# A change to a kernel

A Trainium2 kernel in raw Bass. Each change is traced through the code before it is run; then its result is given, and at the end why.

## The inputs

From the reference program:

~~~python
kernel_name = 'mk_conv_preact_d2_conv_nchw256_718ce3'
~~~

The reference program's inputs, by name, type and shape:

~~~text
x: float32 [4, 256, 64, 64]
L0_conv_w_off: float32 [27, 256, 3, 3]
L0_conv_b_off: float32 [27]
L0_conv_w_conv: float32 [256, 256, 3, 3]
L1_conv_w1: float32 [256, 256, 3, 3]
L1_conv_gamma1: float32 [256]
L1_conv_beta1: float32 [256]
L1_conv_w2: float32 [256, 256, 3, 3]
L1_conv_gamma2: float32 [256]
L1_conv_beta2: float32 [256]
~~~

## The kernel

This version passes the check below. Parts that the changes do not touch are left out, as marked.

~~~python
def build(nc, x, w_off, b_off, w_conv, w1, w2, bn_params, ident, group_avg, sel_hl, base, out):
    import concourse.bass as bass
    from concourse import mybir
    from contextlib import ExitStack
    F32, F32R, I32 = mybir.dt.float32, mybir.dt.float32r, mybir.dt.int32
    ALU, ACT, AX = mybir.AluOpType, mybir.ActivationFunctionType, mybir.AxisListType
    ds = bass.ds
    NB, C, H, W = 4, 256, 64, 64
    CT = C // 128
    TAPS = 9
    RC = 8
    PX = RC * W
    NR = H // RC
    NCH = NB * NR
    PT = PX // 128
# ... lines 16 to 20 left out
    tbl = [nc.dram_tensor(f"pixel_pairs{b}", (PAIR_ROWS, XP, 2, C), F32).ap() for b in range(NB)]
# ... lines 22 to 32 left out
    def need(eng, s, v):
        if not isinstance(v, int) or v > 0:
            eng.wait_ge(s, v)
# ... lines 36 to 41 left out
    def sb(stack, n, shape, dt=F32):
        return stack.enter_context(nc.sbuf_tensor(n, shape, dt))
    def ps(stack, n, shape, dt=F32):
        return stack.enter_context(nc.psum_tensor(n, shape, dt))
    with outer, names:
        qw = sb(outer, "qw", [128, CT, TAPS, C], F32R)
        bn1_stats = sb(outer, "bn1_stats", [128, CT, NCH, 6])
        po = sb(outer, "po", [128, 2, 2, CT, 10, W + 2], F32R)
        po_flat = po[:].rearrange("p q s t h w -> p (q s t h w)")
# ... lines 51 to 53 left out
        class Chunk:
            def __init__(self, b, r, r_half, p, first, last):
                self.b, self.r, self.p, self.first, self.last = b, r, p, first, last
                self.n, self.half = b * NR + r, b * (NR // 2) + r_half
                self.top = 1 if first else 0
                self.rows = 10 - (1 if first else 0) - (1 if last else 0)
                self.y0 = r * RC - (0 if first else 1)
# ... lines 61 to 73 left out
            for r in range(NR - peeled, NR):
                emit(r, r // 2, r % 2, False, r == NR - 1)
        one = ExitStack()
        with one:
# ... lines 78 to 89 stand in the diff
            posi = sb(one, "posi", [128, PT * 18], I32)
            mk = sb(one, "mk", [128, 2, PT * TAPS])
            quad = sb(one, "quad", [128, NR, NG], I32)
            wts = sb(one, "wts", [128, NR, 3 * NG])
            quad_c = sb(one, "quad_c", [128, 2, NG], I32)
            wts_c = sb(one, "wts_c", [128, 2, 3 * NG])
            xx = sb(one, "xx", [128, 4, CT, PX])
            xres, xz = xx[:, 0], xx[:, 3]
            V = xx[:, 1:3].rearrange("p t c x -> p t (c x)").rearrange("p t (j i w) -> p t j i w", j=4, w=W)
            x1c = sb(one, "x1c", [128, CT, PX])
# ... lines 100 to 106 stand in the diff
            st1 = sb(one, "st1", [128, CT, NR, 6])
            mv = sb(one, "mv", [128, CT, 2])
            gm = sb(one, "gm", [128, CT, 2])
            gsq = sb(one, "gsq", [128, CT])
# ... lines 111 to 117 left out
            pause = sb(one, "pause", [128, 2 * TAPS])
            scj = sb(one, "scj", [128, CT])
            bij = sb(one, "bij", [128, CT])
            psA = ps(one, "psA", [128, 512])
            psX = ps(one, "psX", [128, 512])
            psT = ps(one, "psT", [128, CT, PX])
            psD = ps(one, "psD", [128, CT, PX])
            psF = ps(one, "psF", [128, CT, PX])
            ps_yT, ps_om = psX[:, 0:C], psX[:, 256:256 + PT * 27]
            ps_gn0 = psX[:, 384:384 + 2 * CT]
            ps_gn1 = psX[:, 392:392 + 2 * CT]
# ... lines 129 to 134 stand in the diff
            w1_part = [xx[:, 1 + i].rearrange("p t x -> p (t x)")[:, 0:3 * C] for i in range(2)]
            pj = pl[:].rearrange("p q t r w -> p (q t r w)")[:, 0:2 * CT * 10 * (W + 2)].rearrange("p (q t h w) -> p q t h w", q=2, t=CT, h=10)
# ... lines 137 to 143 stand in the diff
            jt_posi = h1_flat[:, 936:936 + PT * 18].bitcast(I32)
            stage2 = G[:, 0:5, :].rearrange("p s c -> p (s c)")[:, 0:NW]
            above2 = G[:, 5:10, :].rearrange("p s c -> p (s c)")[:, 0:NW]
            raw_off = x1c[:].rearrange("p t x -> p (t x)")[:, 0:CT * TAPS * 27].rearrange(
                "p (t k j) -> p t k j", t=CT, k=TAPS)
# ... lines 149 to 159 left out
            s_gnst, s_gnmm, s_gnv, s_gnsq, s_gnok = sem("gn_moments"), sem("gn_group_sums"), sem("gn_var"), sem("gn_sqrt"), sem("gn_ready")
# ... lines 161 to 170 left out
            j_omc, j_om, j_sig, j_ix, j_idx = sem("j_om_evacuated"), sem("j_om_turned"), sem("j_om_ready"), sem("j_index_step"), sem("j_index_ready")
            o_load = [sem(f"o_x_loaded{i}") for i in range(2)]
            o_y, o_hi, o_split, o_conv = sem("o_y_ready"), sem("o_hi_ready"), sem("o_split_ready"), sem("o_conv_done")
            o_tr, o_yt, o_tw = sem("o_y_transposed"), sem("o_yT_ready"), sem("o_table_written")
            o_omc, o_om, o_sig, o_ix, o_idx = sem("o_om_evacuated"), sem("o_om_turned"), sem("o_om_ready"), sem("o_index_step"), sem("o_index_ready")
# ... lines 176 to 190 left out
            def schedule(eng, emit):
                for s in range(0, NB + 1):
                    def at(r, rh, p, first, last):
                        now = [Chunk(b, r, rh, p, first, last) if 0 <= b < NB else None for b in (s + 2, s + 1, s, s - 1)]
                        if last:
# ... lines 196 to 199 left out
                        f, before = now[3], None
                        if f and first and s > 1:
                            before = Chunk(s - 2, NR - 1, NR // 2 - 1, 1, False, True)
                        elif f and not first and s < NB:
# ... lines 204 to 211 stand in the diff
                return pl_b if s == NB and f.p else pl
            def acc_of(s, oc):
                return psD if s == NB and oc else psF
            def f_planes_step(f):
# ... lines 216 to 229 left out
            def _(sp):
                for dst, src in ((idn[:], ident), (gavg[:], group_avg)):
                    sp.dma_start(dst, src).then_inc(s_small, 16)
                for r in range(NR):
                    sp.dma_start(x_all[:, :, r * PX:(r + 1) * PX], rows_of(x, 0, r * RC, RC)).then_inc(h_load[r], 16)
                for dst, src in ((raw_off, w_off.rearrange("(t c) k j -> c t k j", c=128)), (selhl[:], sel_hl),
                                 (base_s[:].rearrange("p r i -> p (r i)"), base.rearrange("p r i -> p (r i)")), (gb[:], bn_params)):
                    sp.dma_start(dst, src).then_inc(s_const, 16)
                sp.wait_ge(s_zero, 2)
                sp.dma_start(boff[0:27, :], b_off.rearrange("(a o) -> a o", o=1)).then_inc(s_const, 16)
# ... lines 240 to 245 left out
                def load_z(z):
                    hold(sp, z_stat, z.n + CREDIT)
                    sp.dma_start(xz, rows_of(x, z.b, z.r * RC, RC)).then_inc(z_load[z.p], 16)
                def load_hz(r):
                    if r >= 4:
                        sp.wait_ge(z_stat, NR + CREDIT + r - 3)
                    sp.dma_start(xx[:, r % 4], rows_of(x, 1, r * RC, RC)).then_inc(hz_load[r % 4], 16)
# ... lines 253 to 261 left out
                def store_x1(b, r, n):
                    hold(sp, d_x1, n + 1 + CREDIT)
                    sp.dma_start(rows_of(x1_d, b, r * RC, RC), x1c[:]).then_inc(d_store, 16)
# ... lines 265 to 281 left out
                def write_table(b, r, src, done):
                    for h in range(2):
                        for up in range(2):
                            dst = tbl[b][ds(r * RC + h + 1 - up, PT, step=2), 1:1 + W, up, :]
                            sp.dma_start(dst.rearrange("t x c -> x t c"), src[64 * h:64 * h + 64, :, :]).then_inc(done, 16)
# ... lines 287 to 305 left out
                def emit(s, z, o, d, f, o2, f2, j, j2, fp, jp):
                    if z:
                        load_z(z)
                    if d:
                        hold(sp, d_x1, d.n + CREDIT)
                        sp.dma_start(xres, rows_of(x, d.b, d.r * RC, RC)).then_inc(d_xl[d.p], 16)
# ... lines 312 to 343 left out
                    for c in (fp, f if s == NB else None):
                        if c:
                            hold(sp, f_h, CT * (c.n + 1) + CREDIT)
                            sp.dma_start(rows_of(h1_d, c.b, c.r * RC, RC), h1c[:]).then_inc(f_store, 16)
# ... lines 348 to 359 left out
            def _(pool):
                pool.memset(ones[:], 1.0).then_inc(s_zero, 1)
                pool.memset(boff[:], 0.0).then_inc(s_zero, 1)
                pool.memset(xf[:], 0.0).then_inc(s_zero, 1)
                pool.memset(po[:].bitcast(F32), 0.0).then_inc(s_zero, 1)
                pool.memset(pl[:].bitcast(F32), 0.0).then_inc(s_zero, 1)
                pool.memset(eps_t[:], EPS).then_inc(s_zero, 1)
                def w2_ternary():
# ... lines 368 to 370 left out
                    pool.tensor_scalar(stage2, stage2, wall[:, 3:4], wall[:, 5:6], ALU.subtract, ALU.is_lt).then_inc(s_w2, 1)
                    pool.wait_ge(s_w2, 1)
                    pool.tensor_tensor(above2, above2, stage2, ALU.subtract).then_inc(s_w2, 1)
# ... lines 374 to 378 left out
                    pool.tensor_tensor(minus, both, g[1], ALU.subtract)
# ... lines 380 to 383 left out
                def emit(s, z, o, d, f, o2, f2, j, j2, fp, jp):
# ... lines 385 to 398 left out
                    hold(pool, d_tr, TAPS * (d.n - 1) + CREDIT)
                    pool.tensor_copy(quad_c[:, d.p, :], quad[:, ds(d.r, 1), :].rearrange("p r i -> p (r i)")).then_inc(d_qpick, 1)
                    hold(pool, d_qpick, d.n + 1)
                    for i in range(NG):
                        if i % PT == RING % PT:
                            hold(pool, d_tr, TAPS * d.n + (i - RING) // PT + 1 + CREDIT)
# ... lines 405 to 407 left out
                schedule(pool, emit)
            @block.scalar
            def _(act):
                act.wait_ge(s_zero, 6)
# ... lines 412 to 423 stand in the diff
                    act.activation(jt_om.rearrange("p t j -> p (t j)"), ps_jom, ACT.Copy).then_inc(j_sig, 1)
                    act.activation(jt_mk[:, 0, :].rearrange("p (t k) -> p t k", t=PT),
                                   ps_jom.rearrange("p (t j) -> p t j", t=PT)[:, :, 18:27], ACT.Sigmoid).then_inc(j_sig, 1)
                def jt_normalise(j):
                    act.wait_ge(j_load[j.p], 16 * j.half)
                    for t in range(CT):
                        v = xf[:, j.p, t, j.top:j.top + j.rows, :]
                        i = act.activation(v, v, ACT.Identity, bias=bij[:, t:t + 1], scale=scj[:, t:t + 1])
                    i.then_inc(j_y, 1)
                def head():
                    group_sqrt((0, 0))
                    act.wait_ge(s_gnok, 1)
                    def y_rows(r):
                        for t in range(CT):
                            v = x_all[:, t, r * PX:(r + 1) * PX]
                            i = act.activation(v, v, ACT.Identity, bias=bij[:, t:t + 1], scale=scj[:, t:t + 1])
                        i.then_inc(h_y, 1)
                    def turned(r):
                        for u in range(2):
# ... lines 443 to 445 left out
                            act.activation(yt_ring[r % 4][:, 2 * u:2 * u + 2, :].rearrange("p t c -> p (t c)"), psT[:, u, :], ACT.Copy).then_inc(h_yt, 1)
# ... lines 447 to 459 left out
                def om_turned(o):
                    act.wait_ge(o_om, o.n + 1)
                    need(act, o_idx, o.n)
                    act.activation(om[:].rearrange("p t j -> p (t j)"), ps_om, ACT.Copy).then_inc(o_sig, 1)
# ... lines 464 to 473 left out
                def emit(s, z, o, d, f, o2, f2, j, j2, fp, jp):
                    for k in range(TAPS):
                        if d and k > 0:
                            st_evac(d, k - 1)
                        if d:
                            if k == 0:
                                act.wait_ge(d_pick, d.n + 1)
                            for t in range(PT):
# ... lines 482 to 484 left out
                                act.activation(g, g, ACT.Copy, scale=wts_c[:, d.p, i:i + 1]).then_inc(d_scaled, 1)
# ... lines 486 to 489 left out
                        if o and 1 <= k < 1 + PT:
# ... lines 491 to 493 left out
                            act.activation(pixel_major(d, o)[:, k - 1, :], ps_yT, ACT.Copy).then_inc(o_yt, 1)
# ... lines 495 to 537 left out
                def st_evac(d, k):
                    need(act, d_tr, TAPS * d.n + k + 1 + CREDIT)
                    need(act, d_conv, TAPS * d.n + k - 2)
                    act.activation(ST[:, k % 3], psT[:], ACT.Copy).then_inc(d_st, 1)
                def planes_hi(s, f):
                    act.wait_ge(f_v, f.n + 1 + CREDIT)
                    act.wait_ge(f_conv, 4 * (f.n if s < NB or f.first else f.n - 1) + FC)
                    for t in range(CT):
                        i = act.activation(planes_of(s, f)[:, 0, t, :, 1:W + 1], V[:, t].rearrange("p j i w -> p (j i) w"), ACT.Copy)
                    i.then_inc(f_hi, 1)
                def h1_begin(s, f, oc):
                    act.wait_ge(f_conv, 4 * f.n + 2 * oc + 1 + FC)
                    act.wait_ge(f_store, 16 * f.n + CREDIT)
                    need(act, f_stat, CT * f.n)
                    act.activation(h1c[:, oc].rearrange("p (i y w) -> p y i w", y=2, w=W)[:, 0],
                                   acc_of(s, oc)[:, 0, 0:256].rearrange("p (i w) -> p i w", w=W), ACT.Copy).then_inc(f_begin, 1)
                def split_hi(o):
# ... lines 555 to 557 left out
                    for t in range(CT):
                        i = act.activation(po[:, o.p, 0, t, rows, 1:W + 1], xo[:, o.p, t, rows, :], ACT.Copy)
# ... lines 560 to 563 left out
                act.sem_inc(o_yt, PT * NR)
                act.sem_inc(o_omc, NR)
# ... lines 566 to 569 left out
            def _(dve):
                count = [0]
                def step(ins):
                    ins.then_inc(s_init, 1)
                    count[0] += 1
                    dve.wait_ge(s_init, count[0])
                for free in (f_v, f_h, o_split, d_x1, d_mac, z_stat):
                    dve.sem_inc(free, CREDIT)
                for done in (o_split, o_idx, z_stat):
                    dve.sem_inc(done, NR)
                dve.sem_inc(o_ix, IXS * NR)
# ... lines 581 to 589 stand in the diff
                    dve.tensor_reduce(wst[:, 1, part:part + 1], raw, AX.X, ALU.max)
                    return dve.tensor_reduce(wst[:, 2, part:part + 1], raw, AX.X, ALU.min)
                def weight_sums_ready(parts):
                    for m, op in enumerate((ALU.add, ALU.max, ALU.min)):
                        ins = dve.tensor_reduce(wst[:, m, 6:7], wst[:, m, 0:parts], AX.X, op)
                    step(ins)
                    dve.tensor_scalar(wst[:, 2, 6:7], wst[:, 2, 6:7], -1.0, None, ALU.mult).then_inc(s_wtr, 1)
                def weight_extremes(m):
                    dve.wait_ge(s_wrd, 2 * m + 1)
                    step(dve.tensor_reduce(wmm[:, 0:1], ps_w_row[m], AX.X, ALU.max))
                    dve.tensor_scalar(wmm[:, 1:3], idn[0:2, 0:2], wmm[:, 0:1], None, ALU.mult).then_inc(s_wtr, 1)
                def weight_limits(m):
                    dve.wait_ge(s_wrd, 2 * m + 2)
                    step(dve.tensor_copy(wall[:, 0:3], ps_w[m]))
                    step(dve.tensor_scalar(wall[:, 3:4], wall[:, 0:1], 1.0 / (C * C * TAPS), None, ALU.mult))
                    step(dve.tensor_tensor(wall[:, 1:2], wall[:, 1:2], wall[:, 3:4], ALU.subtract))
                    step(dve.scalar_tensor_tensor(wall[:, 2:3], wall[:, 2:3], -1.0, wall[:, 3:4], ALU.mult, ALU.subtract))
                    step(dve.tensor_tensor(wall[:, 4:5], wall[:, 1:2], wall[:, 2:3], ALU.subtract))
                    step(dve.tensor_scalar(wall[:, 4:5], wall[:, 4:5], 1.0 / 3.0, None, ALU.mult))
                    step(dve.tensor_tensor(wall[:, 5:6], wall[:, 2:3], wall[:, 4:5], ALU.add))
                    step(dve.tensor_tensor(wall[:, 6:7], wall[:, 1:2], wall[:, 4:5], ALU.subtract))
                def compare_w1(part):
                    t, y = part // 3, part % 3
                    raw, q = w1_part[part % 2], qw[:, t, 3 * y:3 * y + 3, :].rearrange("p k o -> p (k o)")
                    dve.tensor_scalar(q, raw, wall[:, 3:4], wall[:, 6:7], ALU.subtract, ALU.is_gt)
                    step(dve.tensor_scalar(raw, raw, wall[:, 3:4], wall[:, 5:6], ALU.subtract, ALU.is_lt))
                    dve.tensor_tensor(q, q.bitcast(F32), raw, ALU.subtract).then_inc(s_w1p, 1)
                def winograd_w1():
                    for t in range(CT):
# ... lines 619 to 621 left out
                        step(dve.tensor_scalar(mid, q[1].bitcast(F32), 0.5, None, ALU.mult))
                        dve.scalar_tensor_tensor(wino[:, t].rearrange("p k o -> p (k o)"), both, 0.5, mid, ALU.mult, ALU.subtract)
                        step(dve.scalar_tensor_tensor(q[1], both, 0.5, mid, ALU.mult, ALU.add))
                    dve.sem_inc(s_tern, 1)
                GS = 5
                def norm_moments(norm, stats):
                    c = NORMS.index(norm)
                    for t in range(CT):
                        ins = dve.bn_aggr(mv[:, t, :], stats[:, t].rearrange("p r s -> p (r s)"))
                    ins.then_inc(s_gsum, 1)
# ... lines 632 to 636 left out
                def norm_variance(norm):
# ... lines 638 to 643 left out
                    dve.tensor_tensor(gsq[:], gm[:, :, 1], gsq[:], ALU.subtract).then_inc(s_gch, 1)
                    dve.wait_ge(s_gch, GS * c + 4)
                    dve.tensor_scalar(gsq[:], gsq[:], 0.0, None, ALU.max).then_inc(s_gnv, 1)
                def norm_scale(norm, scale, bias):
                    c = NORMS.index(norm)
                    dve.wait_ge(s_gnsq, c + 1)
                    dve.reciprocal(scale, gsq[:]).then_inc(s_gch, 1)
                    dve.wait_ge(s_gch, GS * c + 5)
                    dve.scalar_tensor_tensor(bias, gm[:, :, 0], -1.0, scale, ALU.mult, ALU.mult).then_inc(s_gnok, 1)
# ... lines 653 to 682 left out
                def h1_rows(s, f, oc):
                    dve.wait_ge(f_begin, CT * f.n + oc + 1)
                    dve.wait_ge(f_conv, 4 * f.n + 2 * oc + 2 + FC)
                    acc = acc_of(s, oc)
# ... lines 687 to 691 left out
                    dve.wait_ge(f_part, CT * f.n + oc + 1)
                    dve.tensor_tensor(both, both, acc[:, :, 256:512].rearrange("p b (i w) -> p b i w", w=W), ALU.add).then_inc(f_h, 1)
                    dve.wait_ge(f_h, CT * f.n + oc + 1 + CREDIT)
                    dve.bn_stats(bn1_stats[:, oc, ds(f.n, 1), :].rearrange("p r s -> p (r s)"), h1c[:, oc, :]).then_inc(f_stat, 1)
                def finish_deform(b, r, n, p, half):
                    dve.wait_ge(d_conv, TAPS * (n + 1))
# ... lines 698 to 709 left out
                def indices(o, part, om, pos, posi, mk, sig, ix, idx):
                    c0 = [IXS * o.n + (IX0 if part else 0)]
                    def go(ins):
                        ins.then_inc(ix, 1)
# ... lines 714 to 737 left out
                    for q in range(2):
                        ins = dve.tensor_tensor(kt(w3[:, 1 + q, :]), yx(P, 1 - q), yx(Lf, 1 - q), ALU.mult)
# ... lines 740 to 767 left out
                def head():
# ... lines 769 to 777 left out
                    j0, j1 = Chunk(0, 0, 0, 0, True, False), Chunk(0, 1, 0, 1, False, False)
# ... lines 779 to 801 left out
                def emit(s, z, o, d, f, o2, f2, j, j2, fp, jp):
# ... lines 803 to 809 left out
                    for k in range(TAPS):
# ... lines 811 to 850 left out
                        if s == NB - 1 and k in (1, 3, 5) and (d.is_row(4) or d.is_row(5)):
                            part = k // 2 + (3 if d.is_row(5) else 0)
                            dve.wait_ge(s_w2l, 48 if d.is_row(4) else 96)
                            weight_sums(part, w2_part[k // 2]).then_inc(s_w2p, 1)
# ... lines 855 to 869 left out
                        if s == 0 and k == 3:
                            for r, p0, loaded in ((0, 0, 32), (3, 2, 64), (4, 4, 96)):
                                if d.is_row(r):
                                    dve.wait_ge(s_w1, loaded)
                                    for part in (p0, p0 + 1):
                                        weight_sums(part, w1_part[part % 2]).then_inc(s_w1p, 1)
# ... lines 876 to 902 left out
            def _(pe):
# ... lines 904 to 908 left out
                    pe.wait_ge(s_wtr, 2 * m + 2)
                    pe.matmul(ps_w[m][:, 0:1], ones[:], wst[:, 0, 6:7], start=True, stop=True)
                    pe.matmul(ps_w[m][:, 1:3], ones[0:2, :], wmm[:, 1:3], start=True, stop=True).then_inc(s_wrd, 1)
                def group_sums(norm):
# ... lines 913 to 926 stand in the diff
                    if bank == 0:
                        if oc == 0:
                            if s == 1 and f.first:
                                pe.wait_ge(s_tern, 1)
                            pe.wait_ge(f_split, f.n + 1)
                        pe.wait_ge(f_h, CT * f.n + CREDIT + (oc if s < NB else 0 if oc or f.first else -1))
                    for half, j in enumerate(((1, 0), (2, 3))[bank]):
                        for dx in range(3):
                            for t in range(CT):
                                w = wino[:, t, dx] if j == 2 else qw[:, t, (0, 3, None, 6)[j] + dx]
                                for part in range(2):
                                    ins = pe.matmul(acc[:, bank, half * 256:half * 256 + 256].rearrange("p (h w) -> p h w", w=W),
                                                    w[:, oc * 128:(oc + 1) * 128], p[:, part, t, 4 * j:4 * j + 4, dx:dx + W],
                                                    start=(dx == 0 and t == 0 and part == 0),
                                                    stop=(dx == 2 and t == CT - 1 and part == 1))
                    ins.then_inc(f_conv, 1)
                def deform_tap(d, k):
                    pe.wait_ge(d_st, TAPS * d.n + k + 1)
                    if k == 0:
                        need(pe, d_x1, d.n + CREDIT)
                    for oc in range(CT):
                        for t in range(CT):
                            ins = pe.matmul(psD[:, oc, :], wconv[:, t, k, oc * 128:(oc + 1) * 128], ST[:, k % 3, t, :],
                                            start=(k == 0 and t == 0), stop=(k == TAPS - 1 and t == CT - 1))
                    ins.then_inc(d_conv, 1)
                def turn_om(o):
                    pe.wait_ge(o_omc, o.n + 1)
# ... lines 954 to 970 stand in the diff
                    need(pe, j_sig, 2 * j.n)
                    for t in range(PT):
                        ins = pe.matmul(ps_jom[:, t * 27:(t + 1) * 27], jt_om_c[:, t * 128:(t + 1) * 128], selhl[:], start=True, stop=True)
                    ins.then_inc(j_om, 1)
                def head():
                    j0, j1 = Chunk(0, 0, 0, 0, True, False), Chunk(0, 1, 0, 1, False, False)
                    def turn(r):
                        pe.wait_ge(h_y, r + 1)
                        for u in range(2):
                            if r > 0:
                                pe.wait_ge(h_yt, 2 * (r - 1) + u + 1)
                            for m in range(2):
                                for c in range(CT):
                                    ins = pe.transpose(psT[:, u, (2 * m + c) * 128:(2 * m + c + 1) * 128],
                                                       x_all[:, c, r * PX + (2 * u + m) * 128:r * PX + (2 * u + m + 1) * 128], idn[:])
                            ins.then_inc(h_turn, 1)
                    group_sums((0, 0))
                    for r in range(3):
                        turn(r)
# ... lines 990 to 1003 stand in the diff
                        pe.wait_ge(s_wconv, 16)
                        pe.wait_ge(h_yt, 2 * NR)
                    if s == 0 and d.is_row(5):
                        pe.wait_ge(s_wtr, 2)
# ... lines 1008 to 1013 left out
                    for k in range(TAPS):
                        if f and f.first and k == 1:
                            if o:
                                pe.wait_ge(o_yt, PT * o.n + 1)
                            group_sums((1, f.b))
                            if o:
                                pe.wait_ge(s_gnv, NORMS.index((1, f.b)) + 1)
                        if z and z.last and k == 5:
                            if o:
                                pe.wait_ge(o_yt, PT * (o.n + 1))
                            group_sums((0, z.b))
                        if d:
                            need(pe, d_scaled, NG * d.n + PT * (k + 1) + CREDIT)
                            need(pe, d_st, TAPS * d.n + k)
                            for t in range(PT):
                                for c in range(CT):
                                    ins = pe.transpose(psT[:, c, t * 128:(t + 1) * 128],
                                                       G[:, (PT * k + t) % RING, c * 128:(c + 1) * 128], idn[:])
                            ins.then_inc(d_tr, 1)
# ... lines 1033 to 1047 stand in the diff
                                pe.wait_ge(o_yt, PT * (o.n + 1))
                                if z and z.last:
                                    pe.wait_ge(s_gnv, NORMS.index((0, z.b)) + 1)
                                turn_om(o)
                            if k == 0:
                                need(pe, o_sig, 2 * o.n)
                            if k < PT:
                                need(pe, o_yt, PT * o.n + k)
                                for c in range(CT):
                                    ins = pe.transpose(ps_yT[:, c * 128:(c + 1) * 128],
                                                       xo[:, o.p, c, 1 + 2 * k:3 + 2 * k, :].rearrange("p h w -> p (h w)"), idn[:])
                                ins.then_inc(o_tr, 1)
                        if s == 0 and k == 7 and (d.is_row(4) or d.is_row(5)):
                            pe.wait_ge(o_omc, o.n + 1)
# ... lines 1062 to 1065 left out
                        for oc, bank in (F_UNITS_FIRST if f.first else F_UNITS).get(k, []) if f else []:
                            if k == 0:
                                if fp:
                                    f_unit(s - 1 if f.first else s, fp, oc, bank)
                            elif d:
                                f_unit(s, f, oc, bank)
                    if f and not d:
                        for oc in range(CT):
                            for bank in range(2):
                                f_unit(s, f, oc, bank)
                    if d:
                        deform_tap(d, TAPS - 1)
# ... lines 1078 to 1087 left out
        with two, names2:
# ... lines 1089 to 1161 left out
            def _(pool):
                for side in (0, W + 1):
                    for pieces in (lent, own):
                        ins = pool.memset(pieces[:, :, :, side:side + 1].bitcast(F32), 0.0)
                ins.then_inc(g_zero, 1)
# ... lines 1167 to 1175 left out
            def _(act):
                act.wait_ge(g_ag, 1)
                act.activation(sq[:], sq[:], ACT.Sqrt, bias=eps_t[:, 0:1]).then_inc(g_sq, 1)
                act.wait_ge(g_bn, 1)
                act.wait_ge(g_zero, 1)
                def emit(c):
                    act.wait_ge(g_load[c.p], 16 * (c.half + 1))
                    rows = slice(c.top, c.top + c.rows)
                    for t in range(CT):
                        i = act.activation(xg[:, c.p, t, rows, :], xg[:, c.p, t, rows, :], ACT.Relu,
                                           bias=bias_b[:, 0, t:t + 1], scale=scale_b[:, 0, t:t + 1])
# ... lines 1187 to 1194 left out
                act.activation(sq[:], sq[:], ACT.Sqrt, bias=eps_t[:, 0:1]).then_inc(g_sq, 1)
                act.wait_ge(g_bn, 2)
                with act.Fori(0, NEU // ESLOTS) as j:
                    def relu1(v):
                        act.wait_ge(e_lh[v], 32 * (j + 1))
                        act.wait_ge(e_mac, ESLOTS * j + v - 1 + CR)
                        for t in range(CT):
                            act.activation(ps_r1[:, v % 2, t], h1w[v][t], ACT.Relu,
                                           bias=bias_b[:, 0, t:t + 1], scale=scale_b[:, 0, t:t + 1]).then_inc(e_r1, 1)
# ... lines 1204 to 1215 left out
            def _(dve):
                def batch_norm(m, stats):
# ... lines 1218 to 1229 left out
                    dve.tensor_tensor(bias_b[:, m, :], gb[:, 2 * m + 1, :], bias_b[:, m, :], ALU.subtract).then_inc(g_bn, 1)
# ... lines 1231 to 1241 left out
                def rows_out(c):
                    dve.wait_ge(g_conv, c.n + 1 + CR)
                    dst = h2[:, :, ds(c.n * PX, PX)].rearrange("p t (i y w) -> p t i y w", y=2, w=W)
# ... lines 1245 to 1252 left out
                    dve.tensor_tensor(odd, odd, m[3], ALU.subtract).then_inc(g_h, 1)
# ... lines 1254 to 1294 left out
            def _(pe):
                def emit(c):
                    pe.wait_ge(g_split, c.n + 1 + CR)
                    pe.wait_ge(g_h, c.n - 1 + CR)
                    for j in range(PLANES):
                        for oc in range(CT):
                            for dx in range(3):
                                for t in range(CT):
                                    w = wino[:, t, dx] if j == 2 else qw[:, t, (0, 3, None, 6)[j] + dx]
                                    for part in range(2):
                                        i = pe.matmul(psG[:, c.p, oc, j, :].rearrange("p (h w) -> p h w", h=RP), w[:, oc * 128:(oc + 1) * 128],
                                                      pg(c.p, part, t)[:, RP * j:RP * (j + 1), dx:dx + W],
                                                      start=(dx == 0 and t == 0 and part == 0),
                                                      stop=(dx == 2 and t == CT - 1 and part == 1))
# ... lines 1309 to 1311 left out
def kernel(x, L0_conv_w_off, L0_conv_b_off, L0_conv_w_conv, L1_conv_w1, L1_conv_gamma1, L1_conv_beta1,
           L1_conv_w2, L1_conv_gamma2, L1_conv_beta2):
    import numpy as np
    import concourse.bacc as bacc
    from concourse import mybir
    from concourse.bass_utils import run_bass_kernel_spmd as run
    def by_input(w):
        w = np.asarray(w)
# ... lines 1320 to 1328 stand in the diff
    params = np.stack([np.asarray(v) for v in (L1_conv_gamma1, L1_conv_beta1, L1_conv_gamma2, L1_conv_beta2)])
    params = np.ascontiguousarray(params.reshape(4, 2, 128).transpose(2, 0, 1))
    ins = {"x": np.asarray(x), "w_off": by_input(L0_conv_w_off), "b_off": np.asarray(L0_conv_b_off),
           "w_conv": by_input(L0_conv_w_conv), "w1": by_input(L1_conv_w1), "w2": by_input(L1_conv_w2),
           "bn_params": params, "ident": eye, "group_avg": group, "sel_hl": sel, "base": grid}
    nc = bacc.Bacc("TRN2", target_bir_lowering=False, num_devices=1)
    args = [nc.dram_tensor(f"in_{n}", a.shape, mybir.dt.from_np(a.dtype), kind="ExternalInput").ap() for n, a in ins.items()]
    args.append(nc.dram_tensor("out", (4, 256, 64, 64), mybir.dt.float32, kind="ExternalOutput").ap())
    build(nc, *args)
    r = run(nc, [{f"in_{n}": a for n, a in ins.items()}], core_ids=[0])
    return r.results[0]["out"]
~~~

## The check

Each version is built for the chip and then run in the instruction-level simulator with its race detector on. The run must end, and the outputs must be finite and agree with the reference within bounds. A version can fail by a data race, a semaphore race, a deadlock, NaN or inf, wrong values, a read of memory that it has not written, or a refusal by the build. The simulator fills memory that was never written with NaN and refuses most reads of bytes that still belong to an earlier tile.

## Change 1, to the kernel above

~~~diff
--- before.py
+++ after.py
@@ -78,12 +78,12 @@
             G = sb(one, "G", [128, RING, 4 * C])
             ST = sb(one, "ST", [128, 3, CT, PX])
             wconv = sb(one, "wconv", [128, CT, TAPS, C])
-            woff = sb(one, "woff", [128, CT, TAPS, 64], F32R)
+            woff = sb(one, "woff", [128, CT, 3, 3, 64], F32R)
             xo = sb(one, "xo", [128, 2, CT, 10, W])
             xf = sb(one, "xf", [128, 2, CT, 10, W])
             pl = sb(one, "pl", [128, 2, CT, 16, W + 2], F32R)
             yT = sb(one, "yT", [128, PT, C])
-            om_c = sb(one, "om_c", [64, PX])
+            om_c = sb(one, "om_c", [128, PX])
             om = sb(one, "om", [128, PT, 27])
             base_s = sb(one, "base_s", [128, NR, PT * 18])
             pos = sb(one, "pos", [128, 3, PT * 18])
@@ -100,7 +100,7 @@
             h1c = sb(one, "h1c", [128, CT, PX])
             idn = sb(one, "idn", [128, 128])
             gavg = sb(one, "gavg", [128, 128])
-            selhl = sb(one, "selhl", [64, 27])
+            selhl = sb(one, "selhl", [128, 27])
             boff = sb(one, "boff", [64, 1])
             ones = sb(one, "ones", [128, 128])
             st0 = sb(one, "st0", [128, CT, NR, 6])
@@ -129,6 +129,7 @@
             ps_w_row = [psA[0:2, 0:128], psA[0:2, 0:128]]
             ps_w = [psA[:, 256:259], psA[:, 256:259]]
             ps_jom = psF[:, 1, 0:PT * 27]
+            ps_corner, ps_jcorner = psX[:, 400:400 + W], psF[:, 1, 128:128 + W]
             HW = NW // CT
             x_all = G[:].rearrange("p s c -> p (s c)")[:, 0:CT * H * W].rearrange("p (t x) -> p t x", t=CT)
             g_flat = G[:].rearrange("p s c -> p (s c)")
@@ -137,7 +138,7 @@
             pl_b = po_flat[:, 0:2 * CT * 16 * (W + 2)].rearrange("p (q t r w) -> p q t r w", q=2, t=CT, r=16)
             yt_ring = [ST[:, i].rearrange("p t x -> p (t x)").rearrange("p (t c) -> p t c", t=PT) for i in range(3)] + [yT]
             h1_flat = h1c[:].rearrange("p t x -> p (t x)")
-            jt_om_c = h1_flat[0:64, 0:PX]
+            jt_om_c = h1_flat[:, 0:PX]
             jt_om = h1_flat[:, PX:PX + PT * 27].rearrange("p (t j) -> p t j", t=PT)
             jt_pos = h1_flat[:, 640:640 + 3 * PT * 18].rearrange("p (i x) -> p i x", i=3)
             jt_mk = h1_flat[:, 864:864 + 2 * PT * TAPS].rearrange("p (i x) -> p i x", i=2)
@@ -204,8 +205,10 @@
                             before = f.before()
                         emit(s, *now, *then, *just[0:2], before, just[2])
                     walk(eng, at, 3 if 0 < s < NB - 1 else 5)
-            J_TAPS = {5: [0, 1], 6: [2, 3], 7: [4, 5], 8: [6, 7, 8]}
-            O_TAPS = {0: [0], 1: [1, 2], 2: [3, 4], 3: [5, 6], 4: [7, 8]}
+            PAIR, THIRD, CORNER = (0, 4, 5), (1, 2, 3), 6
+            OFF_UNITS = range(CORNER + 1)
+            J_UNITS = {5: [0, 1], 6: [2, 3], 7: [4], 8: [5, 6]}
+            O_UNITS = {0: [0], 1: [1], 2: [2, 3], 3: [4], 4: [5, 6]}
             F_UNITS = {0: [(1, 1)], 5: [(0, 0)], 6: [(0, 1)], 8: [(1, 0)]}
             F_UNITS_FIRST = {0: [(1, 1)], 6: [(0, 0), (0, 1)], 8: [(1, 0)]}
             def planes_of(s, f):
@@ -412,12 +415,16 @@
                 def group_sqrt(norm):
                     act.wait_ge(s_gnv, NORMS.index(norm) + 1)
                     act.activation(gsq[:], gsq[:], ACT.Sqrt, bias=eps_t[:, 0:1]).then_inc(s_gnsq, 1)
+                def off_evac(dst, acc, corner):
+                    act.activation(dst[0:64, :], acc[0:64, :], ACT.Identity, bias=boff[:, 0:1], scale=1.0)
+                    act.activation(dst[64:128, 0:PX - W], acc[64:128, W:PX], ACT.Copy)
+                    return act.activation(dst[64:128, PX - W:PX], corner[64:128, :], ACT.Copy)
                 def om_evac(o):
                     act.wait_ge(o_conv, o.n + 1 + CREDIT)
-                    act.activation(om_c[:], psA[0:64, :], ACT.Identity, bias=boff[:, 0:1], scale=1.0).then_inc(o_omc, 1)
+                    off_evac(om_c[:], psA[:], ps_corner).then_inc(o_omc, 1)
                 def jt_om_evac(j):
                     act.wait_ge(j_conv, j.n + 1)
-                    act.activation(jt_om_c, psF[0:64, 0, :], ACT.Identity, bias=boff[:, 0:1], scale=1.0).then_inc(j_omc, 1)
+                    off_evac(jt_om_c, psF[:, 0, :], ps_jcorner).then_inc(j_omc, 1)
                 def jt_om_turned(j):
                     act.wait_ge(j_om, j.n + 1)
                     need(act, j_idx, j.n)
@@ -581,9 +588,12 @@
                 step(dve.memset(woff[:].bitcast(F32), 0.0))
                 def offset_weights():
                     dve.wait_ge(s_const, 80)
-                    step(dve.tensor_copy(woff[:, :, :, 0:27], raw_off))
-                    for t in range(CT):
-                        i = dve.tensor_tensor(woff[:, t, :, 32:59], raw_off[:, t], woff[:, t, :, 0:27].bitcast(F32), ALU.subtract)
+                    by_dx = [raw_off[:, t].rearrange("p (y x) j -> p x y j", y=3) for t in range(CT)]
+                    for t in range(CT):
+                        i = dve.tensor_copy(woff[:, t, :, :, 0:27], by_dx[t])
+                    step(i)
+                    for t in range(CT):
+                        i = dve.tensor_tensor(woff[:, t, :, :, 32:59], by_dx[t], woff[:, t, :, :, 0:27].bitcast(F32), ALU.subtract)
                     i.then_inc(s_woff, 1)
                 def weight_sums(part, raw):
                     dve.tensor_reduce(wst[:, 0, part:part + 1], raw, AX.X, ALU.add)
@@ -913,14 +923,21 @@
                     pe.wait_ge(s_gnst, NORMS.index(norm) + 1)
                     pe.matmul(ps_gn1 if norm[0] else ps_gn0, gavg[:], mv[:].rearrange("p k m -> p (k m)"),
                               start=True, stop=True).then_inc(s_gnmm, 1)
-                def conv_tap(c, pad, w, acc, tap, first, last, m):
-                    dy, dx = tap // 3, tap % 3
-                    for oc in range(acc.shape[1]):
-                        for t in range(CT):
-                            for part in range(2):
-                                ins = pe.matmul(acc[:, oc, :].rearrange("p (h w) -> p h w", h=RC), w[:, t, tap, oc * m:(oc + 1) * m],
-                                                pad[:, c.p, part, t, dy:dy + RC, dx:dx + W],
-                                                start=(first and t == 0 and part == 0), stop=(last and t == CT - 1 and part == 1))
+                def off_unit(pad, acc, corner, unit):
+                    dx = unit - 3 if unit in (4, 5) else unit - 1 if unit in THIRD else 0
+                    for t in range(CT):
+                        for part in range(2):
+                            begin, end = t == 0 and part == 0, t == CT - 1 and part == 1
+                            if unit in PAIR:
+                                ins = pe.matmul(acc.rearrange("p (h w) -> p h w", h=RC), woff[:, t, dx, 0:2, :].rearrange("p y m -> p (y m)"),
+                                                pad[:, part, t, 0:RC, dx:dx + W], start=(dx == 0 and begin), stop=(dx == 2 and end))
+                            elif unit in THIRD:
+                                ins = pe.matmul(acc[0:64, :].rearrange("p (h w) -> p h w", h=RC), woff[:, t, dx, 2, :],
+                                                pad[:, part, t, 2:2 + RC, dx:dx + W], start=False, stop=False)
+                            else:
+                                for x in range(3):
+                                    ins = pe.matmul(corner, woff[:, t, x, 0:2, :].rearrange("p y m -> p (y m)"),
+                                                    pad[:, part, t, RC, x:x + W], start=(x == 0 and begin), stop=(x == 2 and end))
                     return ins
                 def f_unit(s, f, oc, bank):
                     acc, p = acc_of(s, oc), planes_of(s, f)
@@ -954,17 +971,14 @@
                     for t in range(PT):
                         ins = pe.matmul(ps_om[:, t * 27:(t + 1) * 27], om_c[:, t * 128:(t + 1) * 128], selhl[:], start=True, stop=True)
                     ins.then_inc(o_om, 1)
-                def jt_conv(j, tap):
-                    if tap == 0:
+                def jt_conv(j, unit):
+                    if unit == 0:
                         pe.wait_ge(j_split, j.n + 1)
                         need(pe, j_omc, j.n)
-                    dy, dx = tap // 3, tap % 3
-                    for t in range(CT):
-                        for part in range(2):
-                            ins = pe.matmul(psF[0:64, 0, :].rearrange("p (h w) -> p h w", h=RC), woff[:, t, tap, :],
-                                            pj[:, part, t, dy:dy + RC, dx:dx + W],
-                                            start=(tap == 0 and t == 0 and part == 0), stop=(tap == TAPS - 1 and t == CT - 1 and part == 1))
-                    if tap == TAPS - 1:
+                    if unit == CORNER:
+                        need(pe, j_sig, 2 * j.n)
+                    ins = off_unit(pj, psF[:, 0, :], ps_jcorner, unit)
+                    if unit == CORNER:
                         ins.then_inc(j_conv, 1)
                 def jt_turn_om(j):
                     pe.wait_ge(j_omc, j.n + 1)
@@ -990,14 +1004,14 @@
                     pe.wait_ge(s_woff, 1)
                     pe.wait_ge(s_const, 80)
                     for r in range(3, 6):
-                        for tap in range(3 * (r - 3), 3 * (r - 2)):
-                            jt_conv(j0, tap)
+                        for unit in OFF_UNITS[3 * (r - 3):3 * (r - 2)]:
+                            jt_conv(j0, unit)
                         turn(r)
                     turn(6)
                     jt_turn_om(j0)
                     turn(7)
-                    for tap in range(TAPS):
-                        jt_conv(j1, tap)
+                    for unit in OFF_UNITS:
+                        jt_conv(j1, unit)
                     group_sums((0, 1))
                 def emit(s, z, o, d, f, o2, f2, j, j2, fp, jp):
                     if s == 0 and d.first:
@@ -1033,15 +1047,17 @@
                             if k > 0:
                                 deform_tap(d, k - 1)
                         if o:
-                            for tap in O_TAPS.get(k, []):
-                                if tap == 0:
+                            for unit in O_UNITS.get(k, []):
+                                if unit == 0:
                                     pe.wait_ge(o_split, o.n + 1 + CREDIT)
                                     need(pe, o_omc, o.n)
-                                ins = conv_tap(o, po, woff, psA[0:64, :].rearrange("p (o x) -> p o x", o=1), tap, tap == 0, tap == TAPS - 1, 64)
-                                if tap == TAPS - 1:
+                                if unit == CORNER:
+                                    need(pe, o_yt, PT * (o.n + 1))
+                                ins = off_unit(po[:, o.p], psA[:], ps_corner, unit)
+                                if unit == CORNER:
                                     ins.then_inc(o_conv, 1)
-                            for tap in J_TAPS.get(k, []) if j else []:
-                                jt_conv(j, tap)
+                            for unit in J_UNITS.get(k, []) if j else []:
+                                jt_conv(j, unit)
                             if k == 2 and jp:
                                 jt_turn_om(jp)
                             if k == 6:
@@ -1320,9 +1336,9 @@
         return np.ascontiguousarray(w.reshape(w.shape[0], w.shape[1], 9).transpose(1, 2, 0))
     eye = np.eye(128, dtype=np.float32)
     group = np.kron(np.eye(16, dtype=np.float32), np.full((8, 8), 1 / 8, np.float32))
-    sel = np.zeros((64, 27), np.float32)
-    sel[np.arange(27), np.arange(27)] = 1
-    sel[32 + np.arange(27), np.arange(27)] = 1
+    sel = np.zeros((128, 27), np.float32)
+    for first in (0, 32, 64, 96):
+        sel[first + np.arange(27), np.arange(27)] = 1
     p, r, t, k = np.ix_(np.arange(128), np.arange(8), np.arange(4), np.arange(9))
     grid = np.stack([8 * r + 2 * t + p // 64 + k // 3, p % 64 + k % 3 + 0 * (r + t)], axis=-1)
     grid = np.ascontiguousarray(grid.reshape(128, 8, 72).astype(np.float32))
~~~

### Trace

1. The diff in order.
 - `woff` is reshaped to [128, CT, 3, 3, 64], with the same bytes per partition. `om_c` and `selhl` grow from 64 to 128 partitions, and `jt_om_c` does likewise in `h1_flat`.
 - New PSUM views: `ps_corner` is `psX[:, 400:464]`; `ps_jcorner` is `psF[:, 1, 128:192]`.
 - `J_TAPS`/`O_TAPS` become `J_UNITS`/`O_UNITS`, with seven units; `CORNER` is 6.
 - `off_evac` replaces one ACT read with three, one of them from the corner.
 - `offset_weights` fills `woff` in (dx, dy) order.
 - `conv_tap` is removed and `off_unit` added. `jt_conv`, the head loops and the `emit` unit loop change, with waits on `j_sig` and `o_yt` before the corner.
 - `sel` on the host has four identity blocks.

2. Is the arithmetic right? Unit 0 is a pair with dx=0, units 1, 2, 3 are thirds with dx=0, 1, 2, and units 4 and 5 are pairs with dx=1, 2. In a pair, `woff[:, t, dx, 0:2, :]` gives 128 stationary columns: partitions 0-63 hold dy=0 and 64-127 hold dy=1, both over padded rows 0..7. Output row y needs dy=1 at padded row y+1, so the upper half must move up one row. `dst[64:128, 0:PX - W]` from `acc[64:128, W:PX]` does that for rows 0..6. Row 7 needs padded row 8, which is `pad[:, part, t, RC, x:x + W]` in the corner. Thirds add dy=2 to partitions 0-63 from rows 2..9. All nine taps are counted once, and the bias enters once, through the lower half.

3. Do the flags hold? Unit 0 starts at t=0, part=0 and covers all 128 partitions of the bank. Thirds have `start=False` on columns already written, so they add. Unit 5 ends the group. The corner is twelve consecutive matmuls with a start on the first. The Trainium skill's PSUM page says a start clears bits over the whole bank; the other psX users seen (`ps_yT`, `ps_om`, `ps_gn0`, `ps_gn1`) are single writes with no open sum between those twelve. This closes.

4. Are `om_c` and `sel` fully written? ACT writes rows 0:64 whole, rows 64:128 columns 0:448, and rows 64:128 columns 448:512. Columns 27..31 and 59..63 of `woff` come from the initial zero memset, so unused rows are finite. `sel` sums four blocks at 0, 32, 64, 96: high and low for each dy group. `by_dx[t]` is [128, 3, 3, 27], matching `woff[:, t, :, :, 0:27]`. `step(i)` follows both copies on DVE before the subtraction. No NaN source appears.

5. Are operands legal? A moving operand is 8x64=512 elements, or 64 for the corner. Output fits one bank: 464 ≤ 512. ACT starts at partition 64. SBUF bytes per partition do not grow. `h1_flat` columns 0:512 precede `jt_om` at 512. No refusal shows.

6. psF bank 1: can the jt corner meet `ps_jom` reads? The corner waits `need(pe, j_sig, 2 * j.n)`, so both ACT reads of the previous `ps_jom` are over. The next `ps_jom` write is behind `pe.wait_ge(j_omc, j.n + 1)`, after the corner was read. In the head, j1's corner wants `j_sig` 2, supplied from j0's `jt_turn_om(j0)`, which PE issues before. In `emit`, `jp` turns at k=2 and the corner comes at k=8. Closed.

7. Does the new `o_yt` wait at k=4 block? PE transposes of chunk o are issued at k=0..3. ACT evacuates at k=1..4. PE at k=4 has already passed `d_scaled` for tap 4 and `d_st` for tap 3, so ACT has reached its k=4 trip. ACT lines 486-489 and 491-493 are left out; nothing printed makes the fourth evacuation need `o_conv`. No deadlock is visible.

8. Who else uses bank psX while ACT reads `ps_corner`? The read window runs from `o_conv` (PE k=4) to `o_omc`, which PE first waits on in `turn_om` at k=6. Between them, PE trip k=5 holds:
 `if z and z.last and k == 5:` / `pe.wait_ge(o_yt, PT * (o.n + 1))` / `group_sums((0, z.b))`.
 That matmul writes `ps_gn0` = `psX[:, 384:388]`, over all 128 partitions.

9. Does something order that write after the corner read? Take s=0, last row: z is batch 2 row 7 (z.n=23), o is batch 1 row 7 (o.n=15). At k=4 the corner waits `o_yt` 64, finishes, and increments `o_conv`. At the head of k=5 PE waits `o_yt` 64, already met, then `s_gnst` from DVE's moments of z. Neither comes from `om_evac`. The block stands before the k=5 `d_scaled` and `d_st` waits, so those do not help either. ACT meanwhile, once `o_conv` is met, reads psA lower, psA upper, then `corner[64:128, :]` in psX. So PE's write and ACT's read share one bank, partitions 64-127, with only disjoint columns.

10. Could `s_gnst` carry the order indirectly? It counts `norm_moments`, which reads `z_stat`-type statistics; the DVE lines placing it in the tap loop, 811-850, are left out, as is the exact trip of `om_evac`. In the printed code the only waits on `o_omc` are PE's own at k=6, in `turn_om`, and at s=0, k=7. No printed edge runs from the evacuation to DVE. In the version before, `om_evac` touched only psA, so psX was idle at k=5 once `o_yt` was full; the wait for `o_yt` there and `s_gnv` before `turn_om` guard this bank precisely, and the new reader lies outside both.

11. DVE is a second party: after `s_gnmm` it reads `ps_gn0` for the variance, and `s_gnv` is waited only by PE at k=6. ACT's corner read may overlap that read too. The Trainium skill's PSUM page says two engines on one bank and quadrant collide even at disjoint columns, reads with reads included.

12. Other places. `group_sums((1, f.b))` at k=1 follows the preceding chunk's `o_omc` wait at k=6, and its `s_gnv` wait precedes the corner at k=4. The previous `ps_om` reads are closed by `need(pe, o_sig, 2 * o.n)` at k=0. psA is still held by `o_omc`.

13. Weighing: values, flags and deadlock close. The psX pairing at k=5 in the last row of s=0 and s=1 does not close on the printed lines. The forecast is a PSUM bank conflict between the group-sum matmul (or its DVE reader) and ACT's corner read, the reservation being the unseen DVE ordering.

Verdict before the run: it fails with a data race (chance of passing: 24 in 100).

### Result

The version failed with a data race.

~~~text
PsumBankConflict: PSUM bank conflict (core 0): Activation READ(psX) and the earlier PE WRITE(psX) both use PSUM bank 1, partitions 64-95, and nothing orders them: the earlier instruction is PE instruction #1582 and engine Activation is only synchronized with PE instructions through #1581.
Prior Instruction I-19629 :  PE Matmult wait:S[gn_moments]>=3 out=[dt.float32@psX_set+384:[[512, 128], [1, 4]]] in=[dt.float32@mv_set:[[4, 128], [1, 4]], dt.float32@gavg_set:[[128, 128], [1, 128]]] start_tensor_calc=True stop_tensor_calc=True tile_size=(128, 128) tile_position=(0, 0)  update:S[gn_group_sums]++1
Current Instruction I-6191 : ACT Activation out=[dt.float32@om_c_set+33216:[[512, 64], [1, 64]]] in=[dt.float32@psX_set+33168:[[512, 64], [1, 64]], 0, 1, 0] func=ActivationFunctionType.Copy  update:S[o_om_evacuated]++1
~~~

## Trying a fix

Steps 8 and 9 found this: in the message, PE #1582 is the `group_sums` matmul into `ps_gn0` (psX+384, `gn_moments` 3), and I-6191 is ACT's read of `ps_corner`, ordered only through #1581. The matmul needs a wait on `o_omc`, placed where ACT can supply it.

~~~diff
--- before.py
+++ after.py
@@ -1033,8 +1033,4 @@
                             if o:
                                 pe.wait_ge(s_gnv, NORMS.index((1, f.b)) + 1)
-                        if z and z.last and k == 5:
-                            if o:
-                                pe.wait_ge(o_yt, PT * (o.n + 1))
-                            group_sums((0, z.b))
                         if d:
                             need(pe, d_scaled, NG * d.n + PT * (k + 1) + CREDIT)
@@ -1047,4 +1043,9 @@
                             if k > 0:
                                 deform_tap(d, k - 1)
+                        if z and z.last and k == 5:
+                            if o:
+                                pe.wait_ge(o_yt, PT * (o.n + 1))
+                                pe.wait_ge(o_omc, o.n + 1)
+                            group_sums((0, z.b))
                         if o:
                             for unit in O_UNITS.get(k, []):
~~~

`o_omc` rises with the corner read, so the matmul and the DVE read behind `s_gnmm` follow it. Standing after tap 5's transposes and `deform_tap(d, 4)`, the wait holds back neither `d_tr` nor `d_conv` from ACT. The risk is deadlock: a left-out ACT or DVE line may need `s_gnmm` before `om_evac` or tap 5's scaling. The trips likely allow it, and no count or space changes. Chance of passing: 77 in 100.

The patched version passed the check.

The run confirms that the wait cures the conflict without a deadlock; the patched version was not run on a chip. The block's move behind tap 5's transposes and `deform_tap(d, 4)` was not tested alone and is not proven needed. It gives up starting the group sum before them. The forecast's DVE and ACT order rests on left-out lines. Another place is `om_evac`, with a wait on `s_gnv` in those rows, untried.

## Why change 1 failed

The Trainium skill's PSUM page gives the rule: two engines may not use one bank and quadrant at once, even at disjoint columns, so something has to order them.

Before the change `om_evac` read only psA, so the `o_yt` wait was enough to free psX for the group sum.

A chip can be harmed too, where the two accesses overlap in time: the same page has a TensorE write against a ScalarE read measured as an error, and says that colliding readers mostly get wrong data.

The trace in hindsight. Steps 8 and 9 decided it, and they hold.

Step 10's "the only waits on `o_omc` are PE's own at k=6, in `turn_om`, and at s=0, k=7" is false: unit 0 at k=0 has `need(pe, o_omc, o.n)`, though that covers only the previous chunk. Step 11's "`s_gnv` is waited only by PE at k=6" is false: ACT waits in `group_sqrt`, and PE also at k=1 for the other norm.

Steps 7 and 10 leaned on left-out lines; the message settles step 10's doubt, since no DVE edge ordered the pair. Step 11's DVE read of `ps_gn0` stands in left-out lines; if it follows `s_gnmm`, as step 11 says, then in the patched version it comes after the corner read; that pair was not run separately.

To carry over. When a change places a new accumulator in spare columns of a shared PSUM bank, check that each of its writes and evacuating reads is ordered, before or after, against every access that a different engine makes to the same bank and quadrant.
